# A change to a kernel

A Trainium2 kernel in raw Bass. Each change is traced through the code before it is run; then its result is given, and at the end why.

## The inputs

From the reference program:

~~~python
kernel_name = 'mk_vit_tower_d2_tok_img768_r4_e685b1'
~~~

The reference program's inputs, by name, type and shape:

~~~text
x: float32 [16, 3, 96, 96]
L0_tok_W_proj: float32 [192, 768]
L0_tok_b_proj: float32 [192]
L0_tok_g_in: float32 [768]
L0_tok_g_out: float32 [192]
L0_attn_W_in: float32 [768, 192]
L0_attn_W_conv: float32 [384, 1, 4]
L0_attn_b_conv: float32 [384]
L0_attn_W_dt: float32 [384, 384]
L0_attn_b_dt: float32 [384]
L0_attn_A_log: float32 [384, 16]
L0_attn_D_skip: float32 [384]
L0_attn_W_B: float32 [16, 384]
L0_attn_W_C: float32 [16, 384]
L0_attn_W_out: float32 [192, 384]
L0_ffn_router_w: float32 [192, 8]
L0_ffn_router_b: float32 [8]
L0_ffn_w1: float32 [8, 192, 512]
L0_ffn_w2: float32 [8, 192, 512]
L0_ffn_w3: float32 [8, 512, 192]
L1_attn_w_qkv: float32 [192, 576]
L1_attn_w_proj: float32 [192, 192]
L1_ffn_input_ids: int32 [1, 512]
L1_ffn_gate_w: float32 [192, 8]
L1_ffn_gate_bias: float32 [8]
L1_ffn_w1: float32 [8, 192, 768]
L1_ffn_w2: float32 [8, 768, 192]
L1_ffn_w3: float32 [8, 192, 768]
L1_ffn_w1s: float32 [192, 768]
L1_ffn_w2s: float32 [768, 192]
L1_ffn_w3s: float32 [192, 768]
~~~

## The kernel

This version passes the check below. Parts that the changes do not touch are left out, as marked.

~~~python
from contextlib import ExitStack
import concourse.bass as bass
import numpy as np
from concourse import mybir
ALU = mybir.AluOpType
ACT = mybir.ActivationFunctionType
F32 = mybir.dt.float32
BF16 = mybir.dt.bfloat16
AX_X = mybir.AxisListType.X
ds = bass.ds
B, CH, IMG, PATCH = 16, 3, 96, 16
SIDE = IMG // PATCH
S = SIDE * SIDE
T = B * S
PD = PATCH * PATCH * CH
D = 192
P = 128
TP = 96
NT = T // TP
KP, KC = 96, D // 96
HB = B // 2
TH = HB * S
PK = PD // P
DI = 2 * D
DC = DI // P
NS = 16
CONV = 4
E = 8
NH, DH = 12, 16
GI = 3
GT = GI * S
NG = -(-B // GI)
HG = 4
HA = NH // HG
EPS = 1e-5
BIG = float(2.0 ** 100)
LIMIT = 10.0
SILU_LIMIT = LIMIT / (1.0 + float(np.exp(-LIMIT)))
EXP_SAFE = 30.0
QUAD = 4
WORK, DECAY = 5, 3
SLOTS = P
CHUNK = 256
ROW = 512
TAGGED = ROW + 4
EXP_MAX = T // SLOTS + 1
SPLIT_EARLY = 5
SPLIT_MID = 8
SPLIT_FIRST = 3
RANK_AT = 64
NQ = NS // QUAD
UNITS = DC * 2 * NQ
TAB = "natural_log_exp_and_others"
class Layer:
    def __init__(self, hid, top, shared):
        self.hid, self.top, self.shared = hid, top, shared
        self.chunks = hid // CHUNK
        self.first = -(-T // SLOTS) if shared else 0
        self.routed = (top * T + E * (SLOTS - 1)) // SLOTS
        self.tiles = self.first + self.routed
        self.experts = E + shared
        self.start = self.first + (3 if shared else 4)
        self.a, self.b, self.d = 2 * hid, hid, hid // P * D
        self.cols = self.a + self.b + self.d
LAYERS = (Layer(512, 1, 0), Layer(768, 2, 1))
def group_tokens(g):
    return min(GT, T - g * GT)
def build(nc, a, out):
    with ExitStack() as ctx:
        def sb(name, shape, dt=F32):
            return ctx.enter_context(nc.sbuf_tensor(name, shape, dt))
        sems = {}
        def sem(name):
            if name not in sems:
                sems[name] = ctx.enter_context(nc.semaphore(name))
            return sems[name]
        class Chain:
            def __init__(self, eng, name):
                self.eng, self.s, self.n = eng, sem(name), 0
            def __call__(self, ins, lag=0):
                self.n += 1
                ins.then_inc(self.s, 1)
                if self.n > lag:
                    self.eng.wait_ge(self.s, self.n - lag)
        ps = ctx.enter_context(nc.psum_tensor("ps", [P, 8, 512], F32))
# ... lines 86 to 93 left out
        eps_tile = sb("eps", [TP, 1])
        L0, L1 = LAYERS
        X0, Y0 = 0, (L1.experts - 1) * L1.cols
        big = sb("big", [P, Y0 + L0.experts * L0.cols])
        wex = (big[:, Y0:], big[:, 0:Y0 + L1.cols])
        wpair = [wex[n].bitcast(BF16).rearrange("p (e c w) -> p e c w", e=LAYERS[n].experts, w=2) for n in range(2)]
        wflat = [wex[n].bitcast(BF16).rearrange("p (e c) -> p e c", e=LAYERS[n].experts) for n in range(2)]
        wf32 = [wex[n].rearrange("p (e c) -> p e c", e=LAYERS[n].experts) for n in range(2)]
        land = sb("land", [P, 2, L1.a // 2])
        o = X0
        def carve(cols, rows=P):
            nonlocal o
            o += cols
            return big[0:rows, o - cols:o]
        U = QUAD * TH
# ... lines 109 to 166 left out
        class Tiles:
            def __init__(self, at, top, width):
# ... lines 169 to 171 left out
                self.row = self.rows[:, 0]
                self.xt = carve(2 * width // 2).bitcast(BF16).rearrange("p (r c) -> p r c", r=2)
                self.xT = carve(2 * ROW // 2).bitcast(BF16).rearrange("p (r k m) -> p r k m", r=2, k=4)
                self.gs = carve(2 * CHUNK).rearrange("p (r c) -> p r c", r=2)
                self.up = carve(2 * CHUNK).rearrange("p (r c) -> p r c", r=2)
# ... lines 177 to 180 left out
                self.back = [big[0:TP, at + NT * D * k:at + NT * D * (k + 1)].rearrange("p (n d) -> p n d", n=NT)
                             for k in range(2)]
        tiles_cols = NT * ROW // 2 + 2 * ROW + 10 * CHUNK + 2 * D
        tl = (Tiles(Y0 - tiles_cols, 1, ROW), Tiles(Y0 + L1.cols, 2, TAGGED))
        shared = carve(NT * D, TP).rearrange("p (n d) -> p n d", n=NT)
        early = min(Y0 - tiles_cols, kbd_at) // L1.cols
        wr = sb("wr", [KP, 2, KC, E])
        rb = sb("rb", [TP, 2, E])
        cst = sb("cst", [TP, 8 + EXP_MAX + E * E + L1.tiles + 2 * NT])
        first = cst[:, 0:8]
        steps = cst[:, 8:8 + EXP_MAX]
        before = cst[:, 8 + EXP_MAX:8 + EXP_MAX + E * E].rearrange("p (e f) -> p e f", e=E)
        numbers = cst[:, 8 + EXP_MAX + E * E:]
        places = cst[:, 8 + EXP_MAX + E * E + L1.tiles:].rearrange("p (k n) -> p k n", k=2)
        tri = sb("tri", [TP, 2, TP], BF16)
        identb = sb("identb", [P, P], BF16)
# ... lines 197 to 210 left out
        xs_d = [nc.dram_tensor(f"sorted{n}", (LAYERS[n].tiles * SLOTS, (ROW, TAGGED)[n] // 2), F32, kind="Internal").ap() for n in range(2)]
        od_d = [nc.dram_tensor(f"made{n}", (LAYERS[n].tiles * SLOTS, D), F32, kind="Internal").ap() for n in range(2)]
        by_token = nc.dram_tensor("by_token", (2 * T + L1.routed * SLOTS, D), F32, kind="Internal").ap()
        per_half = DC * NQ
        c_units = list(range(NQ)) + list(range(per_half - 1, per_half - 1 + NQ))
        def half(ap, n):
            return ap[:, n * TH:(n + 1) * TH]
        def mo_bank(i):
            if i < NT // 2:
                return ps[0:TP, 4 + i // 2, i % 2 * 256:i % 2 * 256 + D]
            return ps[0:TP, i - NT // 2, 0:D]
        def ge(eng, s, value):
            if not isinstance(value, int) or value > 0:
                eng.wait_ge(s, value)
        def all_stored(eng, L):
            for par in range(2):
                eng.wait_ge(sem(f"od{L}_{par}"), 16 * ((LAYERS[L].tiles + 1 - par) // 2))
        def sweep(eng, L, step):
            lay = LAYERS[L]
            start = lay.start
            for n in range(start):
                step(n, n % 2)
            rounds = (lay.tiles - start - 3) // 2
            with eng.Fori(0, rounds) as i:
                for t in range(2):
                    step(2 * i + (start + t), (start + t) % 2)
            for n in range(start + 2 * rounds, lay.tiles):
                step(n, n % 2)
        @block.sync
        def _(sp):
            def load(dst, name, key=None):
                sp.dma_start(dst, a[name]).then_inc(sem("ld_" + (key or name)), 16)
            load(wp, "wp")
            load(gin[:], "gin")
            for n in range(2):
                sp.dma_start(xT[:, :, n * TH:(n + 1) * TH], a["xT"][:, :, n * TH:(n + 1) * TH]).then_inc(
                    sem(f"ld_xT{n}"), 16)
            load(win, "win")
# ... lines 249 to 255 left out
            load(sel, "sel", "proj")
            load(wout, "wout", "proj")
            pieces = 0
            def load_whole(L, e):
                lay = LAYERS[L]
                src = a[f"ex{L}"][e]
                dst = wf32[L][:, e, :]
                done = sem(f"ld_ex{(L * E + e) % 4}")
                sp.dma_start(dst[:, 0:lay.a], src[:, 0:lay.a]).then_inc(done, 16)
                sp.dma_start(dst[:, lay.a + lay.b:], src[:, 2 * lay.a:]).then_inc(done, 16)
            def load_landing(L, e):
                nonlocal pieces
                lay = LAYERS[L]
                for n in range(2):
                    ge(sp, sem("land_used"), pieces - 1)
                    sp.dma_start(land[:, n, 0:lay.b], a[f"ex{L}"][e][:, lay.a + n * lay.b:lay.a + (n + 1) * lay.b]).then_inc(
                        sem(f"ld_land{n}"), 16)
                    pieces += 1
            def load_experts(L, numbers):
                for e in numbers[0:2]:
                    load_whole(L, e)
                for e in numbers:
                    load_landing(L, e)
                    if e + 2 in numbers:
                        load_whole(L, e + 2)
            load(wr[:], "wr")
            load(rb[:], "rb", "wr")
            load(cst[:], "cst", "wr")
            load(tri[:], "tri", "wr")
            load(identb[:], "identb", "wr")
            load_experts(0, range(E))
            def clear(L):
                sp.dma_start(xs_d[L], a["blank"][0:LAYERS[L].tiles * SLOTS, 0:(ROW, TAGGED)[L] // 2]).then_inc(
                    sem(f"cleared{L}"), 16)
            clear(0)
            sp.wait_ge(sem("mo_mm"), NT)
            load_experts(1, range(early))
            clear(1)
            sp.wait_ge(sem("s_mm"), NG * HA)
            load_experts(1, range(early, L1.experts))
            for k in range(2):
                sp.wait_ge(sem(f"od1_{k}"), 16 * ((L1.first + 1 - k) // 2))
            sp.dma_start(shared, od_d[1][0:T].rearrange("(n p) c -> p n c", p=TP)).then_inc(sem("ld_shared"), 16)
            for par in range(2):
                sp.wait_ge(sem(f"placed{par}"), 16 * (L1.routed // 2))
            for n in range(2):
                for k in range(2):
                    m = n * (NT // 2)
                    sp.dma_start(tl[1].back[k][:, m:m + NT // 2, :], by_token[k * T + n * TH:k * T + (n + 1) * TH].rearrange(
                        "(n p) c -> p n c", p=TP)).then_inc(sem(f"back1_{n}"), 16)
            for i in range(NT):
                sp.wait_ge(sem("h_final"), i + 1)
                sp.dma_start(out[i * TP:(i + 1) * TP, :], h[:, i, :]).then_inc(sem("stored"), 16)
            sp.wait_ge(sem("stored"), 16 * NT)
        @block.tensor
        def _(pe):
            def mm(o_, l, r, start, stop):
                return nc.tensor.matmul(o_, l, r, start=start, stop=stop)
            def transposes(src, L):
                if L == 0:
                    pe.wait_ge(sem("ld_ident"), 16)
                for i in range(NT):
                    pe.wait_ge(sem("ln_xn"), L * NT + i + 1)
                    n, j = i // (NT // 2), i % (NT // 2)
                    for k in range(KC):
                        last = nc.tensor.transpose(ps[0:KP, 2 * n + k, j * TP:(j + 1) * TP],
                                                   src[:, i, k * KP:(k + 1) * KP], ident[0:TP, 0:TP])
                    if j == NT // 2 - 1:
                        last.then_inc(sem("ln_tr"), 1)
# ... lines 325 to 351 left out
            def time_steps(m):
                for hf in range(2):
                    for k in range(DC):
                        last = mm(ps[:, 2 + 2 * m + hf, 0:TH], wdt[:, k, m * P:(m + 1) * P], half(xc[:, k, :], hf),
                                  k == 0, k == DC - 1)
                last.then_inc(sem("dt_mm"), 1)
# ... lines 358 to 360 left out
            def spread(bank, row, hf):
                return mm(ps[:, bank, 0:TH], sel[:, row, :], half(bcp, hf), True, True)
            def spread_b(u):
                hf, q = u // (DC * NQ), u % NQ
                for v in (2 * u, 2 * u + 1):
                    if v == 1:
                        pe.wait_ge(sem("dt_ready"), 1)
                    if v >= 2:
                        pe.wait_ge(sem("dbx_done"), v - 1)
                    for j in range(2):
                        last = spread(2 * (v % 2) + j, q * QUAD + 2 * (v % 2) + j, hf)
                    last.then_inc(sem("b_mm"), 1)
            def spread_c(n):
                hf, s = n // NS, n % NS
                if n >= 2:
                    pe.wait_ge(sem("cb_ready"), n - 1)
                spread(4 + n % 2, NS + s, hf).then_inc(sem("c_mm"), 1)
            def sum_states(u):
                g, q = u // NQ, u % NQ
                if u < UNITS - 1:
                    pe.wait_ge(sem("prod_done"), u + 1)
                else:
                    pe.wait_ge(sem("last_prod"), 1)
                if g >= 2 and q == 0:
                    pe.wait_ge(sem("y_evac"), g - 1)
                for j in range(QUAD):
                    last = mm(ps[:, 6 + g % 2, 0:TH], ident[:, :], work[:, u % WORK, j, :],
                              q == 0 and j == 0, q == NQ - 1 and j == QUAD - 1)
                last.then_inc(sem("y_mm"), 1)
            def out_project(hf):
                pe.wait_ge(sem("yz_ready"), DC * (hf + 1))
                pe.wait_ge(sem("cb_ready"), 2 * NS)
                for i in range(hf * (NT // 2), (hf + 1) * (NT // 2)):
                    for c in range(DC):
                        last = mm(mo_bank(i), yz[:, c, i * TP:(i + 1) * TP], wout[:, c, :], c == 0, c == DC - 1)
                    last.then_inc(sem("mo_mm"), 1)
            LAG = 3
# ... lines 398 to 414 left out
            def route(L):
                pe.wait_ge(sem("ld_wr"), 80)
                pe.wait_ge(sem("ln_xnT"), 2 * (2 * L + 2))
                for i in range(NT):
                    for k in range(KC):
                        last = mm(ps[0:TP, 7, i * E:(i + 1) * E], xnT[:, k, i * TP:(i + 1) * TP], wr[:, L, k, :],
                                  k == 0, k == KC - 1)
                last.then_inc(sem(f"route_mm{L}"), 1)
            def rank(L):
                pe.wait_ge(sem(f"chosen{L}"), 1)
                c = chosen[:].rearrange("p n e -> p (n e)")
                r = ps[0:TP, 7, RANK_AT:RANK_AT + (NT + 1) * E]
                mm(r[:, 0:NT * E], tri[:, 0, :], c, True, False)
                for d in range(1, NT):
                    mm(r[:, d * E:NT * E], tri[:, 1, :], c[:, 0:(NT - d) * E], False, d == NT - 1)
                for i in range(NT):
                    last = mm(r[:, NT * E:], tri[:, 1, :], c[:, i * E:(i + 1) * E], i == 0, i == NT - 1)
                last.then_inc(sem(f"rank_mm{L}"), 1)
            def experts(L):
                lay, t = LAYERS[L], tl[L]
                CH = lay.chunks
                split = [(0, 1), (2, 1), (0, 0)]
                def turn_x(n, par):
                    if isinstance(n, int) and n in (lay.first, lay.first + 1):
                        pe.wait_ge(sem(f"ld_sorted{L}"), 32)
                    else:
                        other = 16 if not isinstance(n, int) or n > lay.first else 0
                        pe.wait_ge(sem(f"ld_xt{L}_{par}"), 8 * n + (16 - 8 * par - other))
                    ge(pe, sem(f"xT_done{L}"), n)
                    b = ps[:, 6, 0:ROW // 2].bitcast(BF16).rearrange("p (k m) -> p k m", k=4)
                    for k in range(4):
                        last = nc.tensor.transpose(b[:, k, :], t.xt[:, par, k * P:(k + 1) * P], identb[:, :])
                    last.then_inc(sem(f"tx_mm{L}"), 1)
                def w(kind, e, at, cols, part):
                    v = wpair[L] if kind == "pair" else wflat[L]
                    if isinstance(e, int):
                        v = v[:, e]
                        return v[:, at:at + cols, part] if kind == "pair" else v[:, at:at + cols]
                    v = v[:, ds(e, 1)]
                    if kind == "pair":
                        return v[:, :, at:at + cols, part].rearrange("p a b -> p (a b)")
                    return v[:, :, at:at + cols].rearrange("p a b -> p (a b)")
                def gate_up(n, par, c, e):
                    q, r = CH * n + c, (CH * par + c) % 2
                    if c == 0:
# ... lines 460 to 469 left out
                def turn_h(q, r):
                    ge(pe, sem(f"h_split{L}"), q + 1)
                    ge(pe, sem(f"hT_done{L}"), q - 1)
                    b = ps[:, 2 + r, 0:CHUNK].bitcast(BF16).rearrange("p (k m) -> p k m", k=4)
                    for k in range(4):
                        last = nc.tensor.transpose(b[:, k, :], t.hb[:, r, k // 2, (k % 2) * P:(k % 2 + 1) * P],
                                                   identb[:, :])
                    last.then_inc(sem(f"th_mm{L}"), 1)
                def down(q, r, n, par, c, e):
                    ge(pe, sem(f"hT_done{L}"), q + 1)
                    if c == 0:
                        ge(pe, sem(f"o_done{L}"), n - 1)
                    at = lay.a + lay.b
                    for kk in range(2):
                        for k, (hk, part) in enumerate(((0, 1), (2, 1), (0, 0))):
                            last = mm(ps[:, 4 + par, 0:D], t.hT[:, r, hk + kk, :],
                                      w("pair", e, at + (2 * c + kk) * D, D, part),
                                      c == 0 and kk == 0 and k == 0, c == CH - 1 and kk == 1 and k == 2)
                    if c == CH - 1:
                        last.then_inc(sem(f"d_mm{L}"), 1)
                known = {}
                def expert(n):
                    if isinstance(n, int):
                        if n not in known:
                            known[n] = 0 if n < lay.first else pe.value_load(
                                tei[0:1, L, 0, n:n + 1], min_val=0, max_val=lay.experts - 1)
                        return known[n]
                    return None
                def four(n):
                    word = pe.value_load(tei[0:1, L, 1, ds(n - 2, 1)], min_val=0, max_val=lay.experts ** 4 - 1)
                    digits = []
                    for _ in range(3):
                        digits.append(pe.snap(word % lay.experts))
                        word = pe.snap(word // lay.experts)
                    return digits + [word]
                in_loop = []
                turn_x(0, 0)
                def step(n, par):
                    if isinstance(n, int) and n == lay.first:
                        pe.wait_ge(sem(f"te_ready{L}"), 1)
                    if isinstance(n, int):
                        recent = [expert(n - b) if n >= b else 0 for b in range(3)]
                    else:
                        if par == lay.start % 2:
                            in_loop[:] = four(n)
# ... lines 515 to 518 left out
                    for c in range(CH):
                        q = CH * n + c
                        gate_up(n, par, c, e)
                        if c == 0 and not (isinstance(n, int) and n == lay.tiles - 1):
                            turn_x(n + 1, 1 - par)
                        if not isinstance(n, int) or q >= 2:
                            turn_h(q - 2, (CH * par + c) % 2)
                        if not isinstance(n, int) or q >= 3:
                            back = -((c - 3) // CH)
                            down(q - 3, (CH * par + c + 1) % 2, n - back, (par + back) % 2, (c - 3) % CH, recent[back])
                    if L == 1 and isinstance(n, int) and n == 0:
                        rank(1)
                sweep(pe, L, step)
                Q = CH * lay.tiles
# ... lines 533 to 552 left out
            for g in range(NG):
                G = group_tokens(g)
# ... lines 555 to 561 left out
            def scores(g, aa):
                G, n = group_tokens(g), HA * g + aa
                pe.wait_ge(sem("kbd_done"), aa + 1)
                ge(pe, sem("max_done"), n - 1)
                c = slice(g * GT, g * GT + G)
                mm(ps[0:G, n % 2, 0:HG * GT].rearrange("p (j t) -> p j t", j=HG)[:, :, 0:G], qT[:, aa, c],
                   kbd[:, aa, :, c], True, True).then_inc(sem("s_mm"), 1)
            def minus_maxima(g):
                G = group_tokens(g)
                pe.wait_ge(sem("max_done"), HA * (g + 1))
                ge(pe, sem("qbd_done"), g)
                for aa in range(HA):
                    last = mm(ps[:, 5, aa * GT:aa * GT + G], zm[0:G, g % 2, aa, :], ident[0:G, 0:G], True, True)
                last.then_inc(sem("zm_mm"), 1)
            def scores_turned(g, aa):
                G, n = group_tokens(g), HA * g + aa
                pe.wait_ge(sem("qbd_done"), g + 1)
                ge(pe, sem("p_done"), n - 2)
                mm(ps[0:G, 2 + n % 3, 0:HG * GT].rearrange("p (j t) -> p j t", j=HG)[:, :, 0:G],
                   kT[:, aa, g * GT:g * GT + G], qbd[:, g % 2, aa, :, 0:G], True, True).then_inc(sem("st_mm"), 1)
            def weighted(g, aa):
                G, n = group_tokens(g), HA * g + aa
                pe.wait_ge(sem("p_done"), n + 1)
                if aa == 0:
                    ge(pe, sem("yu_done"), g)
                for j in range(HG):
                    last = nc.tensor.matmul(ps[32 * j:32 * j + 32, 6, aa * GT:aa * GT + G], vaug[0:G, g, HG * aa + j, :],
                                            pT[0:G, n % 3, j * G:(j + 1) * G], start=True, stop=True)
                last.then_inc(sem("pv_mm"), 1)
            def spread_sums(g):
                G = group_tokens(g)
                pe.wait_ge(sem("yu_done"), g + 1)
                ge(pe, sem("sums_read"), g)
                mm(ps[:, 7, 0:HA * GT].rearrange("p (a t) -> p a t", a=HA)[:, :, 0:G], sums, yu[:, g % 2, :, 0:G],
                   True, True).then_inc(sem("sums_mm"), 1)
            for it in range(NG + 3):
# ... lines 598 to 602 left out
                if 1 <= it <= NG:
                    minus_maxima(it - 1)
                turned = it - 2 if 2 <= it < NG + 2 else None
                if turned is not None:
                    scores_turned(turned, 0)
                    scores_turned(turned, 1)
                if it >= 3:
                    spread_sums(it - 3)
                if turned is not None:
                    weighted(turned, 0)
                    scores_turned(turned, 2)
# ... lines 614 to 623 left out
        def _(act):
            link = Chain(act, "act_chain")
            def load(dst, name, key=None):
                act.dma_start(dst, a[name]).then_inc(sem("ld_" + (key or name)), 16)
            load(xtok, "xtok")
            load(bproj[:], "bproj", "tokv")
# ... lines 630 to 632 left out
            def rsqrt(dst, src, tmp, scale):
                link(nc.scalar.activation(tmp, src, ACT.Ln, bias=eps_tile[:, 0:1], scale=scale))
                return nc.scalar.activation(dst, tmp, ACT.Exp, scale=-0.5)
            act.wait_ge(sem("consts"), 1)
            act.wait_ge(sem("ld_xtok"), 16)
            for i in range(NT):
                link(nc.scalar.activation(junk[:, i % 2, :], xtok[:, i, :], ACT.Square,
                                          accum_out=ssq[:, 0, i:i + 1]), 1 if i < NT - 1 else 0)
            rsqrt(ssq[:, 1, :], ssq[:, 0, :], lnv[:], 1.0 / PD).then_inc(sem("r_in"), 1)
            for i in range(NT):
                act.wait_ge(sem("tok_y"), i + 1)
                link(nc.scalar.activation(junk[:, i % 2, 0:D], h[:, i, :], ACT.Square,
                                          accum_out=ssq[:, 2, i:i + 1]), 1 if i < NT - 1 else 0)
            rsqrt(ssq[:, 3, :], ssq[:, 2, :], lnv[:], 1.0 / D).then_inc(sem("r_out"), 1)
            def norm(L):
                act.wait_ge(sem("ln_var"), L + 1)
                rsqrt(rstd[:], mv[:, :, 1], lnv[:], 1.0).then_inc(sem("ln_rstd"), 1)
                for n in range(2):
                    act.wait_ge(sem("ln_tr"), 2 * L + n + 1)
                    nc.scalar.activation(xnT[:, :, n * TH:(n + 1) * TH], ps[0:KP, 2 * n:2 * n + KC, 0:TH],
                                         ACT.Copy).then_inc(sem("ln_xnT"), 1)
# ... lines 654 to 666 left out
            def ln_exp(c):
                act.wait_ge(sem("dt_min"), c + 1)
                link(nc.scalar.activation(dtb[:, c, :], dtb[:, c, :], ACT.Exp))
                nc.scalar.activation(dtb[:, c, :], dtb[:, c, :], ACT.Ln, bias=1.0).then_inc(sem("dt_ln"), 1)
# ... lines 671 to 673 left out
            for u in range(UNITS):
                hf, c, q = u // per_half, u // NQ % DC, u % NQ
                if u == 1:
                    ln_exp(2)
                if q == 0 and hf == 0:
                    act.wait_ge(sem("dt_ready"), c + 1)
                if u >= DECAY:
# ... lines 681 to 686 left out
                        ACT.Exp, scale=negA[:, c, s:s + 1])
                last.then_inc(sem("dA_ready"), 1)
                if u in c_units:
                    k = c_units.index(u)
                    if k >= NQ:
                        act.wait_ge(sem("prod_done"), (DC - 1) * NQ + k % NQ + 1)
                    for n in range(k * QUAD, (k + 1) * QUAD):
                        act.wait_ge(sem("c_mm"), n + 1)
                        nc.scalar.activation(Cb[:, n % NS, :], ps[:, 4 + n % 2, 0:TH],
                                             ACT.Copy).then_inc(sem("cb_ready"), 1)
            def experts(L):
                lay, t = LAYERS[L], tl[L]
                CH = lay.chunks
                x_rows = xs_d[L].rearrange("(n p) c -> n p c", p=P)
                o_rows = od_d[L].rearrange("(n p) c -> n p c", p=P)
                def tile(rows, n):
                    return rows[n] if isinstance(n, int) else rows[ds(n, 1)].rearrange("o p c -> p (o c)")
                def load_x(n, par):
                    if isinstance(n, int) and (n >= lay.tiles or n in (lay.first, lay.first + 1)):
                        return
                    act.dma_start(t.xt[:, par, :].bitcast(F32), tile(x_rows, n)).then_inc(sem(f"ld_xt{L}_{par}"), 16)
                def turned_x(n, par):
                    act.wait_ge(sem(f"tx_mm{L}"), n + 1)
                    nc.scalar.activation(t.xT[:, par].rearrange("p k m -> p (k m)"),
                                         ps[:, 6, 0:ROW // 2].bitcast(BF16), ACT.Copy).then_inc(sem(f"xT_done{L}"), 1)
                def load_next(n, par):
                    if L == 1 and not (isinstance(n, int) and n < lay.first):
                        act.wait_ge(sem("tag_read"), n - (lay.first - 1))
                    load_x(n + 2, par)
                def turned_h(q, r):
                    act.wait_ge(sem(f"th_mm{L}"), q + 1)
                    nc.scalar.activation(t.hT[:, r].rearrange("p k m -> p (k m)"),
                                         ps[:, 2 + r, 0:CHUNK].bitcast(BF16), ACT.Copy).then_inc(sem(f"hT_done{L}"), 1)
                def store(n, par):
                    act.wait_ge(sem(f"o_done{L}"), n + 1)
                    act.dma_start(tile(o_rows, n), t.ot[:, par, :]).then_inc(sem(f"od{L}_{par}"), 16)
                if lay.first:
                    act.wait_ge(sem(f"cleared{L}"), 16)
                    act.wait_ge(sem(f"rows{L}"), 1)
                    act.dma_start(xs_d[L][0:T, 0:ROW // 2].rearrange("(n p) c -> p n c", p=TP),
                                  t.row[:, :, 0:ROW].bitcast(F32)).then_inc(sem(f"in_order{L}"), 16)
                    nc.scalar.activation(t.rows[:, 1, :, 0:ROW], t.row[:, :, 0:ROW], ACT.Copy).then_inc(sem("row_twice"), 1)
                    act.wait_ge(sem(f"in_order{L}"), 16)
                    load_x(0, 0)
                    load_x(1, 1)
                turned_x(0, 0)
                load_next(0, 0)
                def step(n, par):
                    for c in range(CH):
                        q, r = CH * n + c, (CH * par + c) % 2
                        act.wait_ge(sem(f"gu_mm{L}"), q + 1)
                        ge(act, sem(f"h_split{L}"), q - 1)
                        nc.scalar.activation(t.gs[:, r, :], ps[:, r, 0:CHUNK], ACT.Silu).then_inc(sem(f"silu_done{L}"), 1)
                        if c == 0 and not (isinstance(n, int) and n == lay.tiles - 1):
                            turned_x(n + 1, 1 - par)
                        if not isinstance(n, int) or q >= 2:
                            turned_h(q - 2, r)
                        if c == L and not (isinstance(n, int) and n == lay.tiles - 1):
                            load_next(n + 1, 1 - par)
                        if c == CH - 1 and (n >= 2 if isinstance(n, int) else True) and (
                                L == 0 or isinstance(n, int) and n < lay.first + 2):
                            store(n - 2, par)
                sweep(act, L, step)
                for q in range(CH * lay.tiles - 2, CH * lay.tiles):
                    turned_h(q, q % 2)
                if L == 0:
                    for n in range(lay.tiles - 2, lay.tiles):
                        store(n, n % 2)
            norm(1)
# ... lines 756 to 758 left out
            act.preload_act_table_set(TAB)
            act.wait_ge(sem("d_mm0"), L0.tiles)
            load(wqk, "wqk", "attn")
            load(wv, "wv", "attn")
# ... lines 763 to 774 left out
            for g in range(NG):
                G = group_tokens(g)
# ... lines 777 to 779 left out
            def outputs(g):
                G = group_tokens(g)
                act.wait_ge(sem("pv_mm"), HA * (g + 1))
                ge(act, sem("yT_done"), g - 1)
                nc.scalar.activation(yu[:, g % 2, :, 0:G],
                                     ps[:, 6, 0:HA * GT].rearrange("p (a t) -> p a t", a=HA)[:, :, 0:G],
                                     ACT.Copy).then_inc(sem("yu_done"), 1)
            for g in range(NG):
                G = group_tokens(g)
# ... lines 789 to 806 left out
        def _(pool):
            PV = nc.gpsimd
            link = Chain(pool, "pool_chain")
            pieces = 0
            def split(L, e):
                nonlocal pieces
                lay = LAYERS[L]
                n = L * E + e
                pool.wait_ge(sem(f"ld_ex{n % 4}"), 32 * (n // 4 + 1))
                for lo, hi in ((0, lay.a), (lay.a + lay.b, lay.cols)):
                    last = PV.tensor_tensor(wpair[L][:, e, lo:hi, 0], wf32[L][:, e, lo:hi], wpair[L][:, e, lo:hi, 1],
                                            ALU.subtract)
                link(last)
                for n in range(2):
                    pool.wait_ge(sem(f"ld_land{n}"), 16 * (pieces // 2 + 1))
                    f = land[:, n, 0:lay.b]
                    high = f.bitcast(BF16).rearrange("p (c w) -> p c w", w=2)[:, :, 1]
                    at = 2 * lay.a + n * lay.b
                    link(PV.tensor_scalar(wflat[L][0:64, e, at:at + lay.b], high[0:64], 1.0, 0.0, ALU.mult, ALU.add))
                    last = PV.tensor_tensor(wflat[L][64:128, e, at:at + lay.b], f[64:128], high[64:128], ALU.subtract)
                    last.then_inc(sem("land_used"), 1)
                    pieces += 1
                    pool.wait_ge(sem("land_used"), pieces)
            def sort(L):
                lay, t = LAYERS[L], tl[L]
                pool.wait_ge(sem(f"cleared{L}"), 16)
                pool.wait_ge(sem(f"rows{L}"), 1)
                pool.wait_ge(sem(f"slots{L}"), 1)
                for k in range(lay.top):
                    for i in range(NT):
                        PV.indirect_dma_start(out=xs_d[L], out_offset=bass.IndirectOffsetOnAxis(
                            ap=slot[:, L, k, i:i + 1], axis=0), in_=t.rows[:, k, i, :].bitcast(F32),
                            in_offset=None).then_inc(sem(f"sorted{L}"), 16)
                pool.wait_ge(sem(f"sorted{L}"), 16 * lay.top * NT)
                for n in range(lay.first, lay.first + 2):
                    ge(pool, sem(f"tx_mm{L}"), n - 1)
                    pool.dma_start(t.xt[:, n % 2, :].bitcast(F32), xs_d[L][n * P:(n + 1) * P]).then_inc(sem(f"ld_sorted{L}"), 16)
            def bring_back(L):
                lay, t = LAYERS[L], tl[L]
                all_stored(pool, L)
                for i in range(NT):
                    for k in range(lay.top):
                        PV.indirect_dma_start(out=t.back[k][:, i, :], out_offset=None, in_=od_d[L],
                                              in_offset=bass.IndirectOffsetOnAxis(ap=slot[:, L, k, i:i + 1], axis=0)
                                              ).then_inc(sem(f"back{L}"), 16)
            split(0, 0)
            pool.wait_ge(sem("tok_mm"), NT)
            pool.wait_ge(sem("r_in"), 1)
            PV.memset(xpad[:, :, :, 0:CONV - 1], 0.0).then_inc(sem("pads_clear"), 1)
            PV.memset(dA_flat.rearrange("p (b t) -> p b t", t=S)[:, :, 0:1], 0.0).then_inc(sem("rings_clear"), 1)
            for e in range(1, SPLIT_EARLY):
                split(0, e)
            for u in range(UNITS - 1):
                hf, c, q = u // per_half, u // NQ % DC, u % NQ
                pool.wait_ge(sem("scan_done"), u + 1)
                if c == 0:
                    pool.wait_ge(sem("cb_ready"), hf * NS + (q + 1) * QUAD)
                w = work[:, u % WORK]
                PV.tensor_tensor(w, w, Cb[:, q * QUAD:(q + 1) * QUAD, :], ALU.mult).then_inc(sem("prod_done"), 1)
            for e in range(SPLIT_EARLY, SPLIT_MID):
                split(0, e)
            sort(0)
            for e in range(SPLIT_MID, E):
                split(0, e)
            for e in range(SPLIT_FIRST):
                split(1, e)
            bring_back(0)
            pool.wait_ge(sem("d_mm0"), L0.tiles)
            PV.memset(vaug[:, :, :, DH:DH + 1], 1.0)
            PV.memset(vaug[:, :, :, DH + 1:], 0.0)
            PV.memset(zm, 0.0)
            PV.memset(qbd, 0.0)
            pool.wait_ge(sem("h_new"), 3 * NT)
            PV.memset(kbd, 0.0).then_inc(sem("attn_consts"), 1)
            pool.wait_ge(sem("back0"), 16 * NT)
            for e in range(SPLIT_FIRST, L1.experts):
                split(1, e)
            pool.wait_ge(sem("row_twice"), 1)
            sort(1)
            def place(n, par):
                pool.wait_ge(sem("o_done1"), n + 1)
                PV.indirect_dma_start(out=by_token, out_offset=bass.IndirectOffsetOnAxis(ap=tag_to[:, par:par + 1], axis=0),
                                      in_=tl[1].ot[:, par, :], in_offset=None).then_inc(sem(f"placed{par}"), 16)
            for n in range(L1.first, L1.tiles):
                place(n, n % 2)
        @block.vector
        def _(dve):
            link = Chain(dve, "dve_chain")
            V = nc.vector
# ... lines 896 to 908 left out
            def rms(i):
                return V.scalar_tensor_tensor(h[:, i, :], h[:, i, :], ssq[:, 3, i:i + 1], gout[:], ALU.mult, ALU.mult)
# ... lines 911 to 928 left out
            def convolve(c):
                dve.wait_ge(sem("in_x"), 2 * c + 2)
                cv = cacc[:, c, :].rearrange("p (b t) -> p b t", b=B)
                for j in range(CONV):
                    tap = xpad[:, c, :, j:j + S]
                    if j == 0:
                        link(V.tensor_scalar(cv, tap, wconv[:, c, 0:1], bconv[:, c:c + 1], ALU.mult, ALU.add))
                    elif j < CONV - 1:
                        link(V.scalar_tensor_tensor(cv, tap, wconv[:, c, j:j + 1], cv, ALU.mult, ALU.add))
                    else:
                        V.scalar_tensor_tensor(cv, tap, wconv[:, c, j:j + 1], cv, ALU.mult,
                                               ALU.add).then_inc(sem("conv_done"), 1)
# ... lines 941 to 948 left out
            def two(ap):
                return ap.rearrange("p (n t) -> p n t", n=2)
# ... lines 951 to 956 left out
            def low_steps(c):
                dve.wait_ge(sem("dt_mm"), c + 1)
                V.tensor_scalar(two(dtb[:, c, :]), ps[:, 2 + 2 * c:4 + 2 * c, 0:TH], bdt[:, c:c + 1], EXP_SAFE,
                                ALU.add, ALU.min).then_inc(sem("dt_min"), 1)
            def steps_of(c):
                dve.wait_ge(sem("dt_ln"), c + 1)
                V.scalar_tensor_tensor(two(dtb[:, c, :]), ps[:, 2 + 2 * c:4 + 2 * c, 0:TH], bdt[:, c:c + 1],
                                       two(dtb[:, c, :]), ALU.add, ALU.max).then_inc(sem("dt_ready"), 1)
                dve.wait_ge(sem("dt_ready"), c + 1)
                link(V.tensor_tensor(dtx[:, c, :], dtb[:, c, :], xc[:, c, :], ALU.mult))
# ... lines 967 to 969 left out
            def scan(u):
                dve.wait_ge(sem("dA_ready"), u + 1)
                dve.wait_ge(sem("dbx_done"), 2 * u + 2)
                w = work[:, u % WORK].rearrange("p q t -> p (q t)")
                V.tensor_tensor_scan(w, dA[:, u % DECAY].rearrange("p q t -> p (q t)"), w, 0.0, ALU.mult,
                                     ALU.add).then_inc(sem("scan_done"), 1)
            def skip_and_gate(g):
                hf, c = g // DC, g % DC
                dve.wait_ge(sem("y_mm"), NQ * (g + 1))
                V.scalar_tensor_tensor(half(yz[:, c, :], hf), half(xc[:, c, :], hf), dskip[:, c:c + 1],
                                       ps[:, 6 + g % 2, 0:TH], ALU.mult, ALU.add).then_inc(sem("y_evac"), 1)
                dve.wait_ge(sem("y_evac"), g + 1)
                V.tensor_tensor(half(yz[:, c, :], hf), half(yz[:, c, :], hf), half(zs[:, c, :], hf),
                                ALU.mult).then_inc(sem("yz_ready"), 1)
            for u in range(UNITS + 1):
# ... lines 985 to 999 left out
                if u == 1:
                    steps_of(2)
                if u >= NQ + 3 and (u - 3) % NQ == 0:
                    skip_and_gate((u - 3) // NQ - 1)
            dve.wait_ge(sem("scan_done"), UNITS)
# ... lines 1005 to 1008 left out
            def add_state_space(i):
                dve.wait_ge(sem("mo_mm"), i + 1)
                return V.tensor_tensor(h[:, i, :], mo_bank(i), h[:, i, :], ALU.add)
            def rows(L):
                r, half_row = tl[L].row, ROW // 2
                dve.wait_ge(sem("ln_xn"), NT * (2 * L + 2))
                link(V.tensor_copy(r[:, :, 0:D], xn[:]))
                link(V.tensor_tensor(r[:, :, half_row:half_row + D], xn[:], r[:, :, 0:D], ALU.subtract))
                V.tensor_copy(r[:, :, D:half_row], r[:, :, P:D])
                V.tensor_copy(r[:, :, half_row + D:ROW], r[:, :, half_row + P:half_row + D]).then_inc(sem(f"rows{L}"), 1)
            def experts(L, between_tiles=None):
                lay, t = LAYERS[L], tl[L]
                CH = lay.chunks
                def made(n, par):
                    dve.wait_ge(sem(f"d_mm{L}"), n + 1)
                    if L == 0 or isinstance(n, int) and n < lay.first + 2:
                        ge(dve, sem(f"od{L}_{par}"), 8 * n - 8 * par)
                    else:
                        dve.wait_ge(sem(f"od{L}_{par}"), 16 * ((lay.first + 1 - par) // 2))
                        dve.wait_ge(sem(f"placed{par}"), 8 * n - (8 * lay.first + 8 * ((lay.first + par) % 2)))
                    if L == 0 or isinstance(n, int) and n < lay.first:
                        V.tensor_copy(t.ot[:, par, :], ps[:, 4 + par, 0:D]).then_inc(sem(f"o_done{L}"), 1)
                    else:
                        V.tensor_scalar(t.ot[:, par, :], ps[:, 4 + par, 0:D], tag_w[:, par:par + 1], None,
                                        ALU.mult).then_inc(sem(f"o_done{L}"), 1)
                def read_tags(n, par):
                    dve.wait_ge(sem(f"tx_mm{L}"), n + 1)
                    V.tensor_copy(tags[:, par, :], t.xt[:, par, ROW:TAGGED].bitcast(F32)).then_inc(sem("tag_read"), 1)
                def use_tags(n, par):
                    dve.wait_ge(sem("tag_read"), n - (lay.first - 1))
                    if not (isinstance(n, int) and n < lay.first + 2):
                        dve.wait_ge(sem(f"placed{par}"), 8 * n - (8 * lay.first + 8 * ((lay.first + par) % 2)))
                    V.tensor_copy(tag_w[:, par:par + 1], tags[:, par, 1:2])
                    V.tensor_copy(tag_to[:, par:par + 1], tags[:, par, 0:1]).then_inc(sem("tag_moved"), 1)
                    dve.wait_ge(sem("tag_moved"), n - (lay.first - 1))
# ... lines 1044 to 1079 left out
            def bcast(ap):
                return ap.unsqueeze(2).to_broadcast([TP, NT, E])
            def bcast_e(ap):
                return ap.unsqueeze(1).to_broadcast([TP, NT, E])
            def pick(dst, value, top, tmp, best):
                link(V.tensor_tensor(tmp, value, top, ALU.is_ge))
                link(V.tensor_tensor(tmp, tmp, bcast_e(first), ALU.mult))
                link(V.tensor_reduce(best, tmp, AX_X, ALU.max))
                link(V.tensor_tensor(dst, tmp, bcast(best), ALU.is_equal))
            def sums(dst, src, tmp):
                link(V.tensor_tensor(tmp, src[0], src[1], ALU.mult))
                link(V.tensor_reduce(dst, tmp, AX_X, ALU.add))
            def choose(L, picks):
                if len(picks) == 1:
                    V.tensor_copy(chosen[:], picks[0]).then_inc(sem(f"chosen{L}"), 1)
                else:
                    V.tensor_tensor(chosen[:], picks[0], picks[1], ALU.add).then_inc(sem(f"chosen{L}"), 1)
            def slots(L, picks):
# ... lines 1098 to 1114 left out
                J = lay.routed
# ... lines 1116 to 1142 left out
            def add_experts(i):
                return V.scalar_tensor_tensor(h[:, i, :], accb[:, i, :], mp[:, i:i + 1], h[:, i, :], ALU.mult, ALU.add)
# ... lines 1145 to 1157 left out
            def maxima(g, aa):
                G, n = group_tokens(g), HA * g + aa
                dve.wait_ge(sem("s_mm"), n + 1)
                ge(dve, sem("zm_mm"), g - 1)
                V.tensor_reduce(zm[0:G, g % 2, aa, :].rearrange("p (j r) -> p j r", j=HG)[:, :, DH + GI:DH + GI + 1],
                                ps[0:G, n % 2, 0:HG * GT].rearrange("p (j t) -> p j t", j=HG)[:, :, 0:G],
                                AX_X, ALU.max).then_inc(sem("max_done"), 1)
            def queries(g):
                G = group_tokens(g)
                dve.wait_ge(sem("zm_mm"), g + 1)
                ge(dve, sem("st_mm"), HA * (g - 1))
                z = ps[:, 5, 0:HA * GT].rearrange("p (a t) -> p a t", a=HA)
                for j in range(HG):
                    r = slice(32 * j, 32 * j + 32)
                    last = V.tensor_tensor(qbd[r, g % 2, :, j, 0:G], z[r, :, 0:G], qT[r, :, g * GT:g * GT + G], ALU.add)
                last.then_inc(sem("qbd_done"), 1)
            def divide(g):
                G = group_tokens(g)
                dve.wait_ge(sem("sums_mm"), g + 1)
                ge(dve, sem("yT_done"), g)
                V.reciprocal(rden[:, :, 0:G], ps[:, 7, 0:HA * GT].rearrange("p (a t) -> p a t", a=HA)[:, :, 0:G]
                             ).then_inc(sem("sums_read"), 1)
                dve.wait_ge(sem("sums_read"), g + 1)
                V.tensor_tensor(yT[:, :, g * GT:g * GT + G], yu[:, g % 2, :, 0:G], rden[:, :, 0:G],
                                ALU.mult).then_inc(sem("yT_done"), 1)
# ... lines 1183 to 1190 left out
            def add_attention(i):
                dve.wait_ge(sem("ao_mm"), i + 1)
                return V.tensor_tensor(h[:, i, :], ps[0:TP, i, 0:D], h[:, i, :], ALU.add)
# ... lines 1194 to 1244 left out
def kernel(**inputs):
# ... lines 1246 to 1251 left out
    def rows(w, p):
        return w.reshape(w.shape[0] // p, p, w.shape[1]).transpose(1, 0, 2)
    def col(v):
        return v.reshape(-1, P).T
    def every(v):
        return _np.broadcast_to(v, (TP,) + v.shape)
# ... lines 1258 to 1276 left out
    def both(shared, routed):
        return _np.concatenate([f[shared][None], f[routed]], 0)
    def experts(gate, up, down):
        n, hid = gate.shape[0], gate.shape[2]
        gu = _np.stack([gate.reshape(n, D, -1, CHUNK), up.reshape(n, D, -1, CHUNK)], 3).reshape(n, D, 2 * hid)
        dn = down.reshape(n, hid // P, P, D).transpose(0, 2, 1, 3).reshape(n, P, -1)
        return _np.concatenate([gu[:, 0:P], _np.concatenate([gu[:, P:], gu[:, P:]], 1), dn], 2)
    steps = SLOTS * _np.arange(EXP_MAX)
    before = (_np.arange(E)[None, :] < _np.arange(E)[:, None]).reshape(-1)
# ... lines 1286 to 1289 left out
    blank = _np.zeros((slots, TAGGED // 2), _np.float32)
# ... lines 1291 to 1313 left out
    args = {k[3:]: nc.dram_tensor(k, v.shape, _mybir.dt.from_np(v.dtype), kind="ExternalInput").ap()
            for k, v in arrays.items()}
    out = nc.dram_tensor("out_0", (T, D), _mybir.dt.float32, kind="ExternalOutput").ap()
# ... lines 1317 to 1320 left out
~~~

## The check

Each version is built for the chip and then run in the instruction-level simulator with its race detector on. The run must end, and the outputs must be finite and agree with the reference within bounds. A version can fail by a data race, a semaphore race, a deadlock, NaN or inf, wrong values, a read of memory that it has not written, or a refusal by the build. The simulator fills memory that was never written with NaN and refuses most reads of bytes that still belong to an earlier tile. The race detector takes semaphore waits and drains, with what follows from them, as order. Queue order serves between TensorE's matmuls and transposes, except in the row-tile case below; on another engine it does not order a compute instruction's write after an earlier compute instruction's read, whatever the distance. It also counts as data races, when nothing orders them, two engines on one PSUM bank and 32-partition quadrant, reads included; two matmuls from different row tiles of one tiling mode into one bank and quadrant; and two Pool instructions in which different Q7 cores both read or both write the same 16 partitions, the cores being counted from each operand's start partition. A wait on an engine's compute instruction covers its earlier compute instructions. Most reads of SBUF or PSUM bytes last written under another tensor's name are refused, padding included.

## Change 1, to the kernel above

~~~diff
--- before.py
+++ after.py
@@ -45,7 +45,7 @@
 TAGGED = ROW + 4
 EXP_MAX = T // SLOTS + 1
 SPLIT_EARLY = 5
-SPLIT_MID = 8
+SPLIT_MID = 6
 SPLIT_FIRST = 3
 RANK_AT = 64
 NQ = NS // QUAD
~~~

### Trace

1. One hunk. `SPLIT_MID = 8` becomes `SPLIT_MID = 6`. It bounds two Pool loops: `for e in range(SPLIT_EARLY, SPLIT_MID)` before `sort(0)`, and `for e in range(SPLIT_MID, E)` after it. Touched, among others: the expert weights of layer 0 in `big`, the buffer `land`, and the semaphores `ld_ex*`, `ld_land*`, `land_used`, `cleared0`, `sorted0`, `ld_sorted0`. No shape, bank or index changes.

2. Pool order. Before the change it ran split(0,0), splits 1 to 4, the UNITS - 1 products, splits 5, 6, 7, then `sort(0)`, with an empty loop after it because E = 8. After the change it runs split(0,0), 1 to 4, the products, split 5 alone, `sort(0)`, then splits 6 and 7, then split(1,0..2). Every expert is still split once and in the same order, so the Python-level `pieces` counts inside `split` are unchanged.

3. Count of `land_used`. Each split has `for n in range(2)` with `last.then_inc(sem("land_used"), 1)`, so it adds 2. Split e ends with `pool.wait_ge(sem("land_used"), pieces)` at 2(e+1). After split(0,0) the value is 2, after split(0,4) it is 10, and after split(0,5) it is 12. Split(0,6) would bring 14 and split(0,7) 16. So on entry to `sort(0)` the value is now 12, where it used to be 16.

4. What `sort(0)` needs. Its first line is `pool.wait_ge(sem(f"cleared{L}"), 16)`. The only printed increment of `cleared0` is in `clear(L)` on the sync engine: `sp.dma_start(xs_d[L], ...).then_inc(sem(f"cleared{L}"), 16)`. `clear(0)` stands directly after `load_experts(0, range(E))`. Question: does the sync engine reach it while Pool has done only six splits?

5. Sync side by hand. `load_landing` issues two pieces per expert, each behind `ge(sp, sem("land_used"), pieces - 1)`.
   - e = 0: pieces 0 and 1 ask for -1 and 0, so there is no wait.
   - e = 1: pieces 2 and 3 ask for 1 and 2, met by split(0,0).
   - e = 5: pieces 10 and 11 ask for 9 and 10, met after split(0,4).
   - e = 6: pieces 12 and 13 ask for 11 and 12, met after split(0,5).
   - e = 7: piece 14 asks for 13 and piece 15 asks for 14.

   Piece 14 needs the first half of split(0,6), and piece 15 needs its second half. With the value at 12, the sync engine stops at piece 14, and `clear(0)` is behind that wait in its stream.

6. Could another increment lift `land_used` to 13? It is incremented only in `split`, which the Pool block alone calls; that block is printed in full. The next call is split(0,6), after `sort(0)`. The Trainium skill's architecture page says that each engine has its own instruction stream and that engines synchronise only through semaphores; nothing in Pool's stream passes the blocked wait. The cycle is closed: Pool waits for `cleared0`, whose DMA sits behind sync's wait for `land_used` 13, which needs Pool.

7. Could the wait on `cleared0` be met from left-out lines? The left-out sync lines 249 to 255 come before `def clear` and before `load_experts`, so they cannot call it. The remaining gaps lie in other engines' blocks, and no printed line there raises `cleared0`. On the printed lines the cycle stands.

8. Was the old order free of this? With eight splits before `sort(0)`, `land_used` reaches 14 after split(0,6), sync issues both pieces of expert 7 and then `clear(0)`, and split(0,7) gets its data. The old count fits. Seven splits would be the least that suffices; six is one short.

9. Remaining places. Later waits of `sort(0)` on `tx_mm0` use n - 1 = -1 and 0 and so vanish, since `first` is 0 for layer 0. Splits 6 and 7 would have run beside layer 0's experts, and whether `gate_up` waits for each split lies in left-out lines. That order is never reached, because Pool stops in `sort(0)`. Work before that point is ordered as before the change, so no race precedes the stop.

10. Weighing. The cycle between Pool and sync is independent of timing, because it is fixed by counts 12 against 13. Any exposure of the late splits would come after it. The forecast is a deadlock: Pool stuck on `cleared0`, sync stuck on `land_used`, and the remaining engines behind them.

Verdict before the run: it deadlocks (chance of passing: 2 in 100).

### Result

The version deadlocked.

~~~text
DeadlockException: Deadlock detected!
simulate(): machine quiescent with 21 timeline(s) still parked — deadlock:
  core 0 I-114: parked on SemWait { wait: SyncWait { sync_type: semaphore, id: 110, ant_name: Some("land_used"), wait_mode: sem_ge_imm, wait_value: Some(13), wait_reg: None }, receive_overhead_ns: 0 }
  core 0 I-5010: parked on SemWait { wait: SyncWait { sync_type: semaphore, id: 157, ant_name: Some("tx_mm0"), wait_mode: sem_ge_imm, wait_value: Some(1), wait_reg: None }, receive_overhead_ns: 8 }
  core 0 I-5785: parked on SemWait { wait: SyncWait { sync_type: semaphore, id: 115, ant_name: Some("cleared0"), wait_mode: sem_ge_imm, wait_value: Some(16), wait_reg: None }, receive_overhead_ns: 8 }
  core 0 I-6543: parked on SemWait { wait: SyncWait { sync_type: semaphore, id: 159, ant_name: Some("silu_done0"), wait_mode: sem_ge_imm, wait_value: Some(1), wait_reg: None }, receive_overhead_ns: 7 }
[cut]
~~~

## Trying a fix

Steps 4 to 6 found it: I-114, parked on `land_used` 13, is sync before piece 14, and I-5785, on `cleared0` 16, is Pool in `sort(0)`. Clearing must precede the expert loads; the two late splits, step 9's exposure, need a wait before layer 0's matmuls.

~~~diff
--- before.py
+++ after.py
@@ -284,9 +284,9 @@
             load(tri[:], "tri", "wr")
             load(identb[:], "identb", "wr")
-            load_experts(0, range(E))
             def clear(L):
                 sp.dma_start(xs_d[L], a["blank"][0:LAYERS[L].tiles * SLOTS, 0:(ROW, TAGGED)[L] // 2]).then_inc(
                     sem(f"cleared{L}"), 16)
             clear(0)
+            load_experts(0, range(E))
             sp.wait_ge(sem("mo_mm"), NT)
             load_experts(1, range(early))
@@ -508,4 +508,6 @@
                     if isinstance(n, int) and n == lay.first:
                         pe.wait_ge(sem(f"te_ready{L}"), 1)
+                        if L == 0:
+                            pe.wait_ge(sem("land_used"), 2 * E)
                     if isinstance(n, int):
                         recent = [expert(n - b) if n >= b else 0 for b in range(3)]
~~~

`clear(0)` needs no earlier step, so `sort(0)` can finish with `land_used` at 12; split 6 then releases pieces 14 and 15. The tensor engine's new wait for 16 covers every layer 0 split and needs nothing from its experts, so it closes no cycle. Later increments are ordered after the 16 counted ones. The remaining risk is a left-out line that relied on all splits preceding `sort(0)`; that looks small. Chance of passing: 90 in 100.

The patched version passed the check.

The run confirms that issuing `clear(0)` first ends the cycle with `SPLIT_MID = 6` kept; the patched version was not run on a chip. The patch cures the fault. Clearing did not have to precede all the expert loads, as the try says: it had only to come before sync's wait for `land_used` 13, ahead of piece 14. That the late splits "need a wait" is partly a guess: `gate_up`'s waits are left out. The wait for `2 * E`, not tested alone, may be redundant and gives up any overlap of splits 6 and 7 with layer 0's expert matmuls.

## Why change 1 failed

A wait can be met only if the increments it counts do not depend on work behind it; this follows from the code, as step 6 shows. Before the change, the eight splits ahead of `sort(0)`, each ending with Pool's own wait on `land_used`, also came before the loads that raise `ld_sorted0`, which `turn_x` awaits; since Pool had waited for every split when it issued those loads, that wait covered every split. A chip would hang too: the Trainium skill's page on debugging hangs names unsatisfiable semaphore waits as a cause.

The trace in hindsight. The forecast of a deadlock was right, and steps 3 to 6 decided it.

Step 7 is false in "The remaining gaps lie in other engines' blocks": left-out lines also stand in the setup of `build` (such as 197 to 210) and in `kernel`. The conclusion is unaffected, since the parked wait on `cleared0` shows that nothing unseen met it.

Step 8's count holds: seven splits are enough for pieces 14 and 15. Step 9 left open whether `gate_up` waits for the late splits. The runs do not settle that, because the first version stopped earlier and the patched version carries a wait of its own.

To carry over. When a change moves work past a wait on one engine, count the semaphore increments still ahead of that wait, and check whether the engine that must satisfy it is blocked earlier in its own stream on one of the increments moved behind.
